# A change to a kernel

A Trainium2 kernel in raw Bass. Each change is traced through the code before it is run; then its result is given, and at the end why.

## The inputs

The reference program's inputs, by name, type and shape:

~~~text
x: float32 [3125, 32]
src: int32 [53125]
dst: int32 [53125]
edge_attr_32: float32 [53125, 32]
edge_attr_4: float32 [53125, 4]
L0_gnn_W1: float32 [32, 64]
L0_gnn_b1: float32 [64]
L0_gnn_W2: float32 [64, 256]
L0_gnn_b2: float32 [256]
L0_gnn_si_w0: float32 [8, 8]
L0_gnn_si_w1: float32 [8, 8]
L1_gnn_W1_l: float32 [32, 64]
L1_gnn_b1: float32 [64]
L1_gnn_W1_r: float32 [32, 64]
L1_gnn_W2_l: float32 [64, 32]
L1_gnn_b2: float32 [32]
L1_gnn_W2_r: float32 [64, 32]
~~~

## The kernel

This version passes the check below. Parts that the changes do not touch are left out, as marked.

~~~python
from contextlib import ExitStack
import numpy as np
import concourse.bass as bass
from concourse import mybir
from concourse.alu_op_type import AluOpType as ALU
F32 = mybir.dt.float32
I32 = mybir.dt.int32
I16 = mybir.dt.int16
BF16 = mybir.dt.bfloat16
F16 = mybir.dt.float16
U32 = mybir.dt.uint32
ACT = mybir.ActivationFunctionType
AX_X = mybir.AxisListType.X
NODES, EDGES, FEAT = 3125, 53125, 32
MUL = 8
HID0, HID1 = 64, 64
WCOLS = 4 * MUL * MUL
ALPHA, C110, SI_SCALE, EPS = 0.25, 1.0 / np.sqrt(3.0), 1.0 / np.sqrt(8.0), 1e-5
TILE = 125
BLOCKS = NODES // TILE
TILES = EDGES // TILE
GROUP = 5
GROUPS = TILES // GROUP
GEDGES = GROUP * TILE
WINDOW = 64
SHIFT = 6
BODY = 2
BODIES = GROUPS // BODY
USES = [(GROUPS + 1) // 2, GROUPS // 2]
PAIRS = GROUPS // 2
POOLED = PAIRS + 1
POOL_USES = [(POOLED + 1) // 2, POOLED // 2]
# ... lines 33 to 49 stand in the diff
    ident = np.eye(128, dtype=np.float32)
    iota = np.tile(np.arange(WINDOW, dtype=np.float32), (128, 1))
    fold = np.zeros((128, FEAT + 1), np.float32)
    fold[DEG, FEAT] = 1.0
    for o in range(MUL):
        fold[o, o] = fold[5 * MUL + o, o] = ALPHA
        for m in range(3):
# ... lines 57 to 63 stand in the diff
    ctx = ExitStack()
    with ctx:
        def sb(name, shape, dt=F32):
# ... lines 67 to 84 stand in the diff
        sage2_b = sb("sage2_b", [TILE, FEAT])
        src_all = sb("src_all", [TILE, TILES], U32)
        src_slot = [sb(f"src_slot{s}", [TILE, GROUP], U32) for s in range(2)]
        dst_raw = sb("dst_raw", [TILE, TILES], I32)
        dst_f = sb("dst_f", [TILE, TILES])
        dst_rel = sb("dst_rel", [TILE, TILES])
        dstg_raw = sb("dstg_raw", [GROUPS, GEDGES], I32)
        dstg_f = sb("dstg_f", [GROUPS, GEDGES])
        low_high = sb("low_high", [GROUPS, 3])
        diag = sb("diag", [GROUPS, 2, GROUPS])
        base0 = sb("base0", [128, 2, GROUPS])
        base = sb("base", [128, GROUPS])
        base_row = sb("base_row", [1, GROUPS], I32)
        span_f = sb("span_f", [1, 1])
        span_i = sb("span_i", [1, 1], I32)
        sh_all = sb("sh_all", [TILE, TILES, 4])
        shc_all = sb("shc_all", [TILE, TILES, 3])
        x = sb("x", [TILE, BLOCKS, FEAT])
        xc = sb("xc", [TILE, BLOCKS, FEAT])
        sq = sb("sq", [TILE, BLOCKS, FEAT])
# ... lines 105 to 116 stand in the diff
        dprod = sb("dprod", [TILE, GROUP, 3, MUL])
        z_av = [sb(f"z_av{s}", [TILE, GROUP, FEAT]) for s in range(2)]
# ... lines 119 to 125 stand in the diff
        src_b = sb("src_b", [TILE, TILES])
        key = sb("key", [TILE, TILES])
        inside = sb("inside", [TILE, TILES])
        pool_src = [sb(f"pool_src{s}", [TILE, GROUP], U32) for s in range(2)]
        pool_rows = [sb(f"pool_rows{s}", [TILE, GROUP, FEAT]) for s in range(2)]
        pool_hot = [sb(f"pool_hot{s}", [TILE, GROUP, WINDOW]) for s in range(2)]
        parts = sb("parts", [TILE, BLOCKS, 128], BF16)
        row_hot = sb("row_hot", [TILE, 2, GROUP, 128], BF16)
        column_hot = sb("column_hot", [TILE, 2, GROUP, COUNTS], BF16)
        counts = [sb(f"counts{s}", [128, COUNTS], F16) for s in range(2)]
        psum = ctx.enter_context(nc.psum_tensor("psum", [128, 8, BANK], F32))
        weights_ps = [psum[:TILE, 0:5, :].rearrange("p k n -> p (k n)")[:, s * GROUP * WCOLS:(s + 1) * GROUP * WCOLS]
                      .rearrange("p (t n) -> p t n", t=GROUP) for s in range(2)]
# ... lines 139 to 145 stand in the diff
        graph_in = sem("graph_in")
# ... lines 147 to 153 stand in the diff
        diag_summed = sem("diag_summed")
        var_ready = [sem(f"var_ready{k}") for k in range(2)]
        std_ready = [sem(f"std_ready{k}") for k in range(2)]
        h_ready = [sem(f"h_ready{k}") for k in range(2)]
        table_in = [sem(f"table_in{ph}") for ph in range(3)]
        h_turned = [sem(f"h_turned{k}") for k in range(2)]
# ... lines 160 to 168 stand in the diff
        y_ready = sem("y_ready")
        agg_turned = sem("agg_turned")
        out_ready = sem("out_ready")
        out_stored = sem("out_stored")
# ... lines 173 to 181 left out
        added = [sem(f"added{ph}") for ph in range(3)]
# ... lines 183 to 199 left out
        def passes(eng):
            eng.wait_ge(span_ready, 1)
            span = eng.value_load(span_i[0:1, 0:1], min_val=0, max_val=NODES - 1)
            return eng.snap((span >> SHIFT) + 1, min_val=1, max_val=(NODES - 1) // WINDOW + 1)
        def group_of(n0, u, i):
            return i, n0 + i, i % 2, u[i % 2] + i // 2, i >= 1, i >= 2
        def over_groups(eng, n_pass, lead, step, tail, begin=None):
            with eng.Fori(0, n_pass) as j:
                if begin is not None:
                    begin(j)
                n0 = eng.snap(j * GROUPS)
                u = [eng.snap(j * USES[s]) for s in range(2)]
                at = lambda i: (lambda k: group_of(n0, u, i + k) if 0 <= i + k < GROUPS else None)
                lead(at(0))
                for s in range(2):
                    step(at(s))
# ... lines 216 to 221 left out
                step(at(GROUPS - 1))
                tail(at(GROUPS), j)
        def nothing(group):
            pass
        def over_pairs(eng, n_pass, lead, step, tail, begin=None):
            with eng.Fori(0, n_pass) as j:
                if begin is not None:
                    begin(j)
                n0, c0, p0 = eng.snap(j * GROUPS), eng.snap(j * PAIRS), eng.snap(j * POOLED)
                u = [eng.snap(j * POOL_USES[s]) for s in range(2)]
                at = lambda m: (lambda k: (m + k, n0 + 2 * (m + k), c0 + (m + k), p0 + (m + k), (m + k) % 2,
                                           u[(m + k) % 2] + (m + k) // 2, m + k >= 1, m + k >= 2)
                                if m + k >= 0 else None)
                lead(at(0))
                for s in range(2):
                    step(at(s))
# ... lines 238 to 242 left out
                                             2 + s + k >= 1, 2 + s + k >= 2))
                tail(at(PAIRS), j)
        def of_block(t, b):
            return t[:, b:b + (TILE - 1) * BLOCKS + 1:BLOCKS]
# ... lines 247 to 264 stand in the diff
                i, n, s, use, _, third = group(0)
                if third:
                    sp.wait_ge(hid_summed, n - 1)
                sp.dma_start(ef[s][0:FEAT, :], ef_t_in[:, bass.ds(i * GEDGES, GEDGES)]).then_inc(ef_in[s], 16)
# ... lines 269 to 278 stand in the diff
                pool.wait_ge(src_copied, n + 1)
                if third:
                    pool.wait_ge(d_read, n - 1)
                    pool.wait_ge(factors_ready, n - 1)
                pool.wait_ge(table_in[0], 16)
                pool.nop(nofuse=True)
                for t in range(GROUP):
                    pool.indirect_dma_start(
                        out=gath[s][:, t, :], out_offset=None, in_=tables[0],
                        in_offset=bass.IndirectOffsetOnAxis(ap=src_slot[s][:, t:t + 1], axis=0),
                    ).then_inc(gathered[s], 16)
            def end(group, j):
                pool.wait_ge(added[0], (j + 1) * GROUPS)
            over_groups(pool, n_pass, nothing, gather, end)
            for ph in (1, 2):
                def gather_rows(pair, ph=ph):
# ... lines 295 to 298 left out
                    pool.wait_ge(table_in[ph], 16)
                    pool.nop(nofuse=True)
                    for t in range(GROUP):
                        pool.indirect_dma_start(
                            out=pool_rows[s][:, t, :], out_offset=None, in_=tables[ph],
                            in_offset=bass.IndirectOffsetOnAxis(ap=pool_src[s][:, t:t + 1], axis=0),
# ... lines 305 to 307 left out
                def end(pair, j, ph=ph):
                    gather_rows(pair(0))
                    pool.wait_ge(added[ph], (j + 1) * GROUPS)
# ... lines 311 to 316 stand in the diff
            act.dma_start(w2[0:HID0 + 1, :], w2_in).then_inc(par_in, 16)
            act.dma_start(sage1[:, :], sage1_in).then_inc(par_in, 16)
# ... lines 319 to 345 stand in the diff
                    act.wait_ge(gathered[s], use * (16 * GROUP))
                nc.scalar.copy(src_slot[s][:, :], src_all[:, bass.ds(i * GROUP, GROUP)]).then_inc(src_copied, 1)
            def relu(group):
# ... lines 349 to 352 left out
                for a, z, ps in hid_ps:
                    last = nc.scalar.activation(hid[s][0:HID0, a:z], ps, ACT.Relu, bias=b1[:, 0:1])
                last.then_inc(hid_ready, 1)
            def distances(to, i):
                for t in range(GROUP):
                    last = nc.scalar.activation(to[:, t, :], iota[:TILE, :], ACT.Abs,
                                                bias=dst_rel[:, bass.ds(i * GROUP + t, 1)])
                return last
            def one_hot(to, of):
                return nc.scalar.activation(to, of, ACT.Relu, bias=1.0, scale=-1.0)
            def group_one_hot(group):
# ... lines 364 to 370 left out
                one_hot(hot[s][:, :, :], distance[s][:, :, :]).then_inc(hot_ready, 1)
            def factors(group):
# ... lines 373 to 376 left out
                for t in range(GROUP):
                    nc.scalar.activation(z_av[s][:, t, :], gath[s][:, t, :], ACT.Copy,
                                         scale=sh_all[:, bass.ds(i * GROUP + t, 1), 0])
                nc.scalar.copy(z_sd[s][:, :, 0, :], gath[s][:, :, 0:MUL]).then_inc(factors_ready, 1)
# ... lines 381 to 392 left out
            def end(group, j):
                factors(group(-1))
                group_one_hot(group(-1))
# ... lines 396 to 403 stand in the diff
                    if third:
                        act.wait_ge(pool_in[ph - 1][s], use * (16 * GROUP))
                    nc.scalar.copy(pool_src[s][:, :], src_all[:, bass.ds(2 * m * GROUP, GROUP)]
# ... lines 407 to 416 left out
                def copy_counts(pair, ph=ph):
# ... lines 418 to 422 left out
                    nc.scalar.copy(counts[s][:, 0:first], psum[:, 4 * s, 0:first])
                    nc.scalar.copy(counts[s][:, first:].rearrange("p (k n) -> p k n", k=3),
                                   psum[:, 4 * s + 1:4 * s + 4, 0:rest]).then_inc(counts_ready[ph - 1], 1)
# ... lines 426 to 434 left out
                def end(pair, j, ph=ph):
                    copy_counts(pair(-1))
                    pool_one_hot(pair(0))
# ... lines 438 to 446 stand in the diff
                    act.wait_ge(y_ready, 1)
                    act.dma_start(tables[2].rearrange("(p b) f -> p b f", b=BLOCKS), h[:, :, :]).then_inc(table_in[2], 16)
            act.wait_ge(out_ready, 1)
# ... lines 450 to 455 stand in the diff
            def turn_h(k):
                pe.wait_ge(h_ready[k], 1)
# ... lines 458 to 464 stand in the diff
            pe.wait_ge(filled, 1)
            pe.wait_ge(h_t_ready[0], 1)
            for ph in range(3):
                def hidden(group):
# ... lines 469 to 472 left out
                    for a, z, ps in hid_ps:
                        last = nc.tensor.matmul(ps, w1[:, :], ef[s][:, a:z], start=True, stop=True)
                    last.then_inc(hid_summed, 1)
                def weights(group):
# ... lines 477 to 480 left out
                    for t in sorted(range(GROUP), key=lambda t: t == SHARED[s]):
                        if t == SHARED[s] and second:
                            pe.wait_ge(weights_read, n)
                        last = nc.tensor.matmul(weights_ps[s][:, t, :], hid[s][:, t * TILE:(t + 1) * TILE], w2[:, :],
                                                start=True, stop=True)
                    last.then_inc(weights_ready, 1)
                def window(group):
                    i, n, s, use, second, third = group
                    pe.wait_ge(msg_ready, n + 1)
                    pe.wait_ge(hot_ready, n + 1)
# ... lines 491 to 497 stand in the diff
                    pe.wait_ge(added[ph], (j + 1) * GROUPS)
                if ph == 0:
                    def ahead(group):
# ... lines 501 to 509 left out
                    with pe.Fori(0, n_pass) as j:
                        n0 = pe.snap(j * GROUPS)
                        u = [pe.snap(j * USES[s]) for s in range(2)]
                        at = lambda i: (lambda k: group_of(n0, u, i + k) if 0 <= i + k < GROUPS else None)
                        lead(at(0))
                        ahead(at(0))
# ... lines 516 to 518 left out
                                ahead(lambda k, s=s: (None, n + (s + k), (s + k) % 2,
                                                      u[(s + k) % 2] + b + (s + k) // 2, 2 + s + k >= 1, 2 + s + k >= 2))
                        ahead(at(GROUPS - 2))
# ... lines 522 to 540 stand in the diff
                        pe.wait_ge(edges_hot[ph - 1], counted * GROUP + (t + 1))
                        if t == 0 and third:
                            pe.wait_ge(added[ph], n - 2)
                        for k, (a, z) in enumerate(zip(COUNT_CUTS, COUNT_CUTS[1:])):
                            last = nc.tensor.matmul(psum[:, 4 * s + k, 0:z - a], row_hot[:, s, t, :],
                                                    column_hot[:, s, t, a:z], start=(t == 0), stop=(t == GROUP - 1))
                        last.then_inc(tile_counted[ph - 1], 1)
                    def counted_window(pair, ph=ph):
                        m, n, counted, _, s, _, _, _ = pair
                        pe.wait_ge(counts_ready[ph - 1], counted + 1)
                        for b in range(BLOCKS):
                            last = nc.tensor.matmul(counted_ps[s], parts[:, b, :],
                                                    counts[s][:TILE, b * WINDOW:(b + 1) * WINDOW],
                                                    start=(b == 0), stop=(b == BLOCKS - 1))
                        last.then_inc(summed[ph], 1)
                    def pooled_window(pair, ph=ph):
# ... lines 557 to 559 left out
                        for t in range(GROUP):
                            last = nc.tensor.matmul(pooled_ps[s], pool_rows[s][:, t, :], pool_hot[s][:, t, :],
                                                    start=(t == 0), stop=(t == GROUP - 1))
                        last.then_inc(summed[ph], 1)
# ... lines 564 to 569 left out
                    def end_pairs(pair, j, ph=ph):
                        counted_window(pair(-1))
                        pooled_window(pair(-1))
                        pe.wait_ge(added[ph], pair(0)[1] - 2)
                        pooled_window(pair(0))
# ... lines 575 to 587 stand in the diff
                                                    of_block(h1_t, b), sage2[:, :], start=True, stop=True)
                        last.then_inc(y_summed, 1)
                        pe.wait_ge(y_ready, 1)
# ... lines 591 to 597 stand in the diff
        def _(dve):
            vec = nc.vector
            steps = [0]
            def done(ins):
# ... lines 602 to 626 stand in the diff
            done(vec.tensor_tensor(low_high[:, 2:3], low_high[:, 1:2], low_high[:, 0:1], ALU.subtract))
# ... lines 628 to 646 stand in the diff
                done(vec.reciprocal(stat[:, 3, :], stat[:, 2, :]))
                done(vec.tensor_tensor(xc[:, :, :], xc[:, :, :], spread(stat[:, 3, :], FEAT), ALU.mult))
                if k == 0:
                    vec.tensor_scalar(h[:, :, 0:MUL], xc[:, :, 0:MUL], 0.0, None, ALU.max)
                    vec.tensor_scalar(h[:, :, MUL:FEAT].rearrange("p b (m i) -> p b m i", m=3),
                                      xc[:, :, MUL:FEAT].rearrange("p b (i m) -> p b m i", m=3), 0.0, None,
                                      ALU.max).then_inc(h_ready[k], 1)
                else:
                    vec.tensor_scalar(h[:, :, :], xc[:, :, :], 0.0, None, ALU.max).then_inc(h_ready[k], 1)
            def spread(a, n):
# ... lines 657 to 662 stand in the diff
                                  dst_f[:, :].rearrange("p (g t) -> p g t", t=GROUP), ALU.subtract)
                vec.tensor_copy(base_row[:, :], base[0:1, :]).then_inc(base_ready[ph], 1)
                dve.wait_ge(base_ready[ph], j * 2 + 1)
            def move_windows(ph, j):
                dve.wait_ge(added[ph], (j + 1) * GROUPS)
                vec.tensor_scalar(base[:, :], base[:, :], float(WINDOW), float(NODES), ALU.add,
                                  ALU.min).then_inc(base_ready[ph], 1)
                dve.wait_ge(base_ready[ph], j * 2 + 2)
            def add_window(ph, group, sums, behind=False):
                i, n, s, use, _, _ = group
                at = dve.value_load(base_row[0:1, bass.ds(i, 1)], min_val=0, max_val=NODES)
# ... lines 674 to 681 stand in the diff
                dve.wait_ge(gathered[s], (use + 1) * (16 * GROUP))
                vec.tensor_tensor(dprod[:, :, :, :], gath[s][:, :, MUL:FEAT].rearrange("p t (m i) -> p t m i", m=3),
                                  shc.unsqueeze(3).to_broadcast([TILE, GROUP, 3, MUL]), ALU.mult).then_inc(d_read, 1)
            def sum_factor_d(group):
                i, n, s, use, _, _ = group
                dve.wait_ge(d_read, n + 1)
                vec.tensor_reduce(z_sd[s][:, :, 1, :], dprod[:, :, :, :].rearrange("p t m i -> p t i m"), AX_X,
                                  ALU.add).then_inc(d_ready, 1)
            def products(group):
# ... lines 691 to 695 left out
                vec.tensor_tensor(prod[:, :, 0, :, :], w[:, :, 0:64].rearrange("p t (i o) -> p t i o", i=MUL),
                                  z_av[s][:, :, 0:MUL].unsqueeze(3).to_broadcast([TILE, GROUP, MUL, MUL]), ALU.mult)
                vec.tensor_tensor(
                    prod[:, :, 1:4, :, :].rearrange("p t m i o -> p t (m i) o"),
                    w[:, :, 64:128].rearrange("p t (m n) -> p t m n", m=1).to_broadcast([TILE, GROUP, 3, 64]),
                    z_av[s][:, :, MUL:FEAT].unsqueeze(3).to_broadcast([TILE, GROUP, 3 * MUL, MUL]), ALU.mult)
                vec.tensor_tensor(prod[:, :, 4:6, :, :].rearrange("p t c i o -> p t (c i) o"),
                                  w[:, :, 128:256].rearrange("p t (i o) -> p t i o", o=MUL),
                                  z_sd[s][:, :, :, :].rearrange("p t c i -> p t (c i)").unsqueeze(3)
                                  .to_broadcast([TILE, GROUP, 2 * MUL, MUL]), ALU.mult).then_inc(weights_read, 1)
            def sum_products(group):
# ... lines 707 to 710 left out
                vec.tensor_reduce(msg[s][:, :, 0:SUMS].rearrange("p t (c o) -> p t c o", c=UNITS),
                                  prod[:, :, :, :, :].rearrange("p t c i o -> p t c o i"), AX_X,
                                  ALU.add).then_inc(products_summed, 1)
            def times_sh1(group):
                i, n, s, use, _, _ = group
                dve.wait_ge(products_summed, n + 1)
                vec.tensor_tensor(msg[s][:, :, SUMS:SH_SUMS].rearrange("p t (m o) -> p t m o", m=3),
                                  msg[s][:, :, 4 * MUL:5 * MUL].unsqueeze(2).to_broadcast([TILE, GROUP, 3, MUL]),
                                  sh_all[:, bass.ds(i * GROUP, GROUP), 1:4].unsqueeze(3)
                                  .to_broadcast([TILE, GROUP, 3, MUL]), ALU.mult).then_inc(msg_ready, 1)
            def messages(group):
                sum_factor_d(group(0))
                if group(-2) is not None:
                    add_window(0, group(-2), acc)
# ... lines 725 to 730 left out
            for ph in range(3):
                sums = acc if ph == 0 else stack if ph == 1 else acc
                done(vec.tensor_copy(base[:, :], base0[:, 0, :]))
                if ph == 0:
# ... lines 735 to 738 left out
                    def end(group, j):
                        add_window(0, group(-2), acc)
                        times_sh1(group(-1))
# ... lines 742 to 747 stand in the diff
                    done(vec.tensor_scalar(src_p[:, :], src_p[:, :], ROUND, None, ALU.subtract))
# ... lines 749 to 756 stand in the diff
                    steps[0] += 1
                    last.then_inc(step_dve, 1)
                    dve.wait_ge(step_dve, steps[0])
                    layernorm_relu(1)
                    vec.reciprocal(inv[:, :], degree[:, :]).then_inc(inv_ready, 1)
                else:
                    high, mid, low = (parts[:, :, k * FEAT:(k + 1) * FEAT] for k in range(PARTS))
                    done(vec.tensor_copy(high, h[:, :, :]))
                    done(vec.tensor_tensor(xc[:, :, :], h[:, :, :], high, ALU.subtract))
                    done(vec.tensor_copy(mid, xc[:, :, :]))
                    vec.tensor_tensor(low, xc[:, :, :], mid, ALU.subtract).then_inc(parts_ready[ph - 1], 1)
                    def add_pair_window(pair, pooled, ph=ph, sums=sums):
                        m, n, _, _, s, _, second, _ = pair
                        at = dve.value_load(base_row[0:1, bass.ds(2 * m + (1 - pooled), 1)], min_val=0, max_val=NODES)
                        dve.wait_ge(summed[ph], n + (1 + pooled))
# ... lines 772 to 778 stand in the diff
                        for t in range(GROUP):
                            if third:
                                dve.wait_ge(tile_counted[ph - 1], counted * GROUP + (t + 1 - 2 * GROUP))
                            e = (2 * m + 1) * GROUP + t
                            vec.tensor_scalar(row_hot[:, s, t, 0:TILE], columns[:TILE, 0:TILE],
                                              src_p[:, bass.ds(e, 1)], None, ALU.is_equal)
                            vec.tensor_scalar(column_hot[:, s, t, :], columns[:TILE, :],
                                              key[:, bass.ds(e, 1)], None, ALU.is_equal).then_inc(edges_hot[ph - 1], 1)
# ... lines 787 to 789 left out
                    def begin(j, ph=ph):
# ... lines 791 to 794 left out
                        vec.tensor_scalar(inside[:, :], dst_rel[:, :], -float(WINDOW), None, ALU.is_gt)
                        key_done(vec.tensor_tensor(key[:, :], src_b[:, :], dst_rel[:, :], ALU.subtract), 1)
                        key_done(vec.tensor_tensor(key[:, :], key[:, :], inside[:, :], ALU.mult), 2)
                        key_done(vec.tensor_scalar(inside[:, :], dst_rel[:, :], 0.0, None, ALU.is_le), 3)
                        key_done(vec.tensor_tensor(key[:, :], key[:, :], inside[:, :], ALU.mult), 4)
                        key_done(vec.tensor_scalar(key[:, :], key[:, :], -1.0, None, ALU.add), 5)
                    def end(pair, j, ph=ph):
# ... lines 802 to 804 left out
                        last_at = dve.value_load(base_row[0:1, GROUPS - 1:GROUPS], min_val=0, max_val=NODES)
                        dve.wait_ge(summed[ph], (j + 1) * GROUPS)
                        dve.wait_ge(added[ph], pair(0)[1])
                        to = sums[0:FEAT, bass.ds(last_at, WINDOW)]
# ... lines 809 to 819 stand in the diff
                            y = psum[:TILE, k, 0:(z - a) * 2 * FEAT].rearrange("p (b f) -> p b f", f=2 * FEAT)
                            vec.tensor_copy(h[:, a:z, :], y[:, :, 0:FEAT])
                            last = vec.tensor_tensor(x[:, a:z, :], x[:, a:z, :], y[:, :, FEAT:2 * FEAT], ALU.add)
                        done(last)
                        vec.tensor_tensor(x[:, :, :], x[:, :, :],
                                          sage2_b[:, :].unsqueeze(1).to_broadcast([TILE, BLOCKS, FEAT]),
                                          ALU.add).then_inc(y_ready, 1)
                    else:
# ... lines 828 to 836 stand in the diff
    from concourse.bass_utils import run_bass_kernel_spmd as _run
    a = {k: np.asarray(v) for k, v in inputs.items()}
    order = [0, 2, 1, 3]
    w2 = np.concatenate([a["L0_gnn_W2"], a["L0_gnn_b2"][None]], axis=0).reshape(HID0 + 1, 4, MUL * MUL)[:, order]
    laid = {
# ... lines 842 to 844 left out
        "dst_groups": a["dst"].reshape(GROUPS, GEDGES),
        "ef_t": a["edge_attr_32"].T,
        "sh": a["edge_attr_4"].reshape(TILES, TILE, 4).transpose(1, 0, 2),
        "w1": a["L0_gnn_W1"], "b1": a["L0_gnn_b1"].reshape(HID0, 1), "w2": w2.reshape(HID0 + 1, WCOLS),
        "si0": a["L0_gnn_si_w0"], "si1": a["L0_gnn_si_w1"],
        "sage1": np.concatenate([a["L1_gnn_W1_l"]] * PARTS + [a["L1_gnn_W1_r"]], axis=0),
        "sage1_b": a["L1_gnn_b1"].reshape(HID1, 1),
        "sage2": np.concatenate([a["L1_gnn_W2_l"], a["L1_gnn_W2_r"]], axis=1),
        "sage2_b": a["L1_gnn_b2"].reshape(1, FEAT),
        "const": constants(),
        "columns": np.arange(COUNTS, dtype=np.int16).reshape(1, COUNTS),
# ... lines 856 to 858 left out
    for name, v in laid.items():
        v = np.ascontiguousarray(v)
        arrays[f"in_{name}_dram"] = v
        args.append(nc.dram_tensor(f"in_{name}_dram", v.shape, mybir.dt.from_np(v.dtype), kind="ExternalInput").ap())
    args.append(nc.dram_tensor("out_dram", (NODES, FEAT), F32, kind="ExternalOutput").ap())
# ... lines 864 to 866 left out
~~~

## The check

Each version is built for the chip and then run in the instruction-level simulator with its race detector on. The run must end, and the outputs must be finite and agree with the reference within bounds. A version can fail by a data race, a semaphore race, a deadlock, NaN or inf, wrong values, a read of memory that it has not written, or a refusal by the build. The simulator fills memory that was never written with NaN and refuses most reads of bytes that still belong to an earlier tile.

## Change 1, to the kernel above

~~~diff
--- before.py
+++ after.py
@@ -33,17 +33,17 @@
 COUNTS = BLOCKS * WINDOW
 COUNT_CUTS = [0, 7 * WINDOW, 13 * WINDOW, 19 * WINDOW, COUNTS]
 PARTS = 3
-SUM_ROWS = PARTS * FEAT
 ROUND = float(3 << 22)
 assert BLOCKS * TILE == NODES and TILES * TILE == EDGES and GROUPS * GROUP == TILES
 assert GROUPS == BODIES * BODY + 1 and PAIRS % 2 == 0 and WINDOW == 1 << SHIFT
 UNITS = 6
 SUMS = UNITS * MUL
 SH_SUMS = SUMS + 3 * MUL
-DEG = 96
+DEG = SH_SUMS
+ROWS = PARTS * FEAT
 ACC = NODES + WINDOW
 OUT0 = FEAT + 1
-OUT0_BLOCKS = 15
+OUT0_BLOCKS = 13
 CHUNK = 500
 BANK = 512
 def constants():
@@ -57,7 +57,7 @@
             fold[(1 + m) * MUL + o, MUL + 3 * o + m] = ALPHA
             fold[SUMS + m * MUL + o, MUL + 3 * o + m] = ALPHA
     parts_sum = np.zeros((128, FEAT), np.float32)
-    parts_sum[:SUM_ROWS] = np.tile(np.eye(FEAT, dtype=np.float32), (PARTS, 1))
+    parts_sum[:ROWS] = np.tile(np.eye(FEAT, dtype=np.float32), (PARTS, 1))
     return np.concatenate([ident, iota, fold, parts_sum], axis=1)
 def gnn(nc, x_in, src_in, dst_tiles_in, dst_groups_in, ef_t_in, sh_in, w1_in, b1_in, w2_in, si0_in, si1_in,
         sage1_in, sage1_b_in, sage2_in, sage2_b_in, const_in, columns_in, out):
@@ -67,18 +67,20 @@
             return ctx.enter_context(nc.sbuf_tensor(name, shape, dt))
         def sem(name):
             return ctx.enter_context(nc.semaphore(name))
+        inv_row = nc.dram_tensor("inv_row", (1, NODES), F32, kind="Internal").ap()
         tables = [nc.dram_tensor(f"table{ph}", (NODES, FEAT), F32, kind="Internal").ap() for ph in range(3)]
         const = sb("const", [128, 128 + WINDOW + OUT0 + FEAT])
         ident, iota = const[:, 0:128], const[:, 128:128 + WINDOW]
         fold = const[:, 128 + WINDOW:128 + WINDOW + OUT0]
-        parts_sum = const[0:SUM_ROWS, 128 + WINDOW + OUT0:]
+        parts_sum = const[0:ROWS, 128 + WINDOW + OUT0:]
         columns = sb("columns", [128, COUNTS], I16)
         ones = sb("ones", [128, 128])
         eps = sb("eps", [128, 1])
+        eps_root = sb("eps_root", [128, 1])
         w1 = sb("w1", [128, HID0])
         b1 = sb("b1", [HID0, 1])
         w2 = sb("w2", [128, WCOLS])
-        si = sb("si", [FEAT, FEAT])
+        si = fold[ROWS:128, 0:FEAT]
         sage1 = sb("sage1", [128, HID1])
         sage1_b = sb("sage1_b", [HID1, 1])
         sage2 = sb("sage2", [HID1, 2 * FEAT])
@@ -105,12 +107,11 @@
         h = sb("h", [TILE, BLOCKS, FEAT])
         stat = sb("stat", [TILE, 4, BLOCKS])
         acc = sb("acc", [128, ACC])
-        h_t = sb("h_t", [HID1, NODES])
-        h1_t = h_t
+        h1_t = sb("h1_t", [HID1, NODES])
         stack = sb("stack", [128, ACC])
         degree = sb("degree", [TILE, BLOCKS])
         inv = sb("inv", [TILE, BLOCKS])
-        inv_deg = sb("inv_deg", [SUM_ROWS, NODES])
+        inv_deg = sb("inv_deg", [ROWS, NODES])
         gath = [sb(f"gath{s}", [TILE, GROUP, FEAT]) for s in range(2)]
         ef = [sb(f"ef{s}", [128, GEDGES]) for s in range(2)]
         hid = [sb(f"hid{s}", [128, GEDGES]) for s in range(2)]
@@ -119,7 +120,7 @@
         z_sd = [sb(f"z_sd{s}", [TILE, GROUP, 2, MUL]) for s in range(2)]
         distance = [sb(f"distance{s}", [TILE, GROUP, WINDOW]) for s in range(2)]
         prod = sb("prod", [TILE, GROUP, UNITS, MUL, MUL])
-        msg = [sb(f"msg{s}", [TILE, GROUP, 128]) for s in range(2)]
+        msg = [sb(f"msg{s}", [TILE, GROUP, ROWS]) for s in range(2)]
         hot = [sb(f"hot{s}", [TILE, GROUP, WINDOW]) for s in range(2)]
         src_f = sb("src_f", [TILE, TILES])
         src_p = sb("src_p", [TILE, TILES])
@@ -139,7 +140,7 @@
         SHARED = [GROUP - 1, 0]
         FIRST = (GROUP - 1) * TILE
         hid_ps = [(0, FIRST, psum[:HID0, 5, 0:FIRST]), (FIRST, GEDGES, psum[:HID0, 6, 0:TILE])]
-        window_ps = [psum[:, 7, 0:WINDOW]] * 2
+        window_ps = psum[0:ROWS, 7, 0:WINDOW]
         counted_ps = [psum[:, 4 * s, 0:WINDOW] for s in range(2)]
         pooled_ps = [psum[:FEAT, 4 * s + 1, 0:WINDOW] for s in range(2)]
         const_in_s = sem("const_in_s")
@@ -147,7 +148,8 @@
         x_in_s = sem("x_in_s")
         par_in = sem("par_in")
         filled = sem("filled")
-        si_zeroed = sem("si_zeroed")
+        groups_in = sem("groups_in")
+        eps_ready = sem("eps_ready")
         zeroed = sem("zeroed")
         span_ready = sem("span_ready")
         diag_ready = sem("diag_ready")
@@ -160,9 +162,9 @@
         h_t_ready = [sem(f"h_t_ready{k}") for k in range(2)]
         out0_summed = sem("out0_summed")
         inv_ready = sem("inv_ready")
-        inv_turned = sem("inv_turned")
-        inv_deg_ready = sem("inv_deg_ready")
-        mean_ready = [sem(f"mean_ready{k}") for k in range(2)]
+        inv_stored = sem("inv_stored")
+        inv_deg_in = sem("inv_deg_in")
+        mean_ready = sem("mean_ready")
         sage1_summed = sem("sage1_summed")
         h1_ready = sem("h1_ready")
         y_summed = sem("y_summed")
@@ -247,18 +249,18 @@
         block = ctx.enter_context(nc.Block())
         @block.sync
         def _(sp):
+            sp.dma_start(x[:, :, :], x_in.rearrange("(p b) f -> p b f", b=BLOCKS)).then_inc(x_in_s, 16)
+            sp.dma_start(dstg_raw[:, :], dst_groups_in).then_inc(groups_in, 16)
             sp.dma_start(const[:, :], const_in).then_inc(const_in_s, 16)
-            sp.dma_start(dstg_raw[:, :], dst_groups_in).then_inc(graph_in, 16)
-            sp.dma_start(x[:, :, :], x_in.rearrange("(p b) f -> p b f", b=BLOCKS)).then_inc(x_in_s, 16)
+            sp.dma_start(src_all[:, :], src_in.bitcast(U32)).then_inc(graph_in, 16)
             sp.dma_start(dst_raw[:, :], dst_tiles_in).then_inc(graph_in, 16)
-            sp.dma_start(src_all[:, :], src_in.bitcast(U32)).then_inc(graph_in, 16)
             sp.dma_start(sh_all[:, :, :], sh_in).then_inc(graph_in, 16)
-            sp.dma_start(columns[:, :], columns_in.broadcast_to([128, COUNTS])).then_inc(par_in, 16)
-            sp.wait_ge(si_zeroed, 1)
+            sp.wait_ge(const_in_s, 16)
             sp.dma_start(si[0:MUL, 0:MUL], si0_in).then_inc(par_in, 16)
             for m in range(3):
                 sp.dma_start(si[MUL * (m + 1):MUL * (m + 2), MUL + m:MUL + m + 3 * MUL - 2:3], si1_in,
                              allow_slow_non_contiguous=True).then_inc(par_in, 16)
+            sp.dma_start(columns[:, :], columns_in.broadcast_to([128, COUNTS])).then_inc(par_in, 16)
             n_pass = passes(sp)
             sp.wait_ge(zeroed, 1)
             def load_edges(group):
@@ -269,10 +271,25 @@
             def end(group, j):
                 sp.wait_ge(added[0], (j + 1) * GROUPS)
             over_groups(sp, n_pass, nothing, load_edges, end)
+            sp.wait_ge(inv_ready, 1)
+            sp.dma_start(inv_row.rearrange("o (p b) -> (o p) b", b=BLOCKS), inv[:, :]).then_inc(inv_stored, 16)
+            sp.wait_ge(inv_stored, 16)
+            sp.wait_ge(table_in[1], 16)
+            sp.dma_start(inv_deg[:, :], inv_row.broadcast_to([ROWS, NODES])).then_inc(inv_deg_in, 16)
             sp.wait_ge(out_stored, 16)
         @block.gpsimd
         def _(pool):
-            nc.gpsimd.memset(si[:, :], 0.0).then_inc(si_zeroed, 1)
+            gps = nc.gpsimd
+            gps.memset(eps[:, :], EPS).then_inc(eps_ready, 1)
+            gps.memset(ones[:, :], 1.0)
+            gps.memset(w1[:, :], 0.0)
+            gps.memset(ef[0][:, :], 0.0)
+            gps.memset(ef[1][:, :], 0.0)
+            gps.memset(w2[:, :], 0.0).then_inc(zeroed, 1)
+            for s in range(2):
+                gps.memset(msg[s][:, :, DEG:ROWS], 1.0)
+                gps.memset(hid[s][:, :], 1.0)
+            gps.memset(acc[:, :], 0.0).then_inc(filled, 1)
             n_pass = passes(pool)
             def gather(group):
                 i, n, s, use, _, third = group(0)
@@ -311,6 +328,8 @@
                 over_pairs(pool, n_pass, nothing, step, end)
         @block.scalar
         def _(act):
+            act.wait_ge(eps_ready, 1)
+            nc.scalar.activation(eps_root[:, :], eps[:, :], ACT.Sqrt)
             act.wait_ge(zeroed, 1)
             act.dma_start(w1[0:FEAT, :], w1_in).then_inc(par_in, 16)
             act.dma_start(b1[:, :], b1_in).then_inc(par_in, 16)
@@ -319,27 +338,25 @@
             act.dma_start(sage1_b[:, :], sage1_b_in).then_inc(par_in, 16)
             act.dma_start(sage2[:, :], sage2_in).then_inc(par_in, 16)
             act.dma_start(sage2_b[:, :], sage2_b_in.broadcast_to([TILE, FEAT])).then_inc(par_in, 16)
-            act.wait_ge(filled, 1)
-            def turned_out(to):
-                rows = to.shape[0]
-                to = to.rearrange("f (p b) -> f b p", b=BLOCKS)
-                for c in range(0, BLOCKS, 4):
-                    w = min(4, BLOCKS - c)
-                    last = nc.scalar.copy(to[:, c:c + w, :],
-                                          psum[:rows, c // 4, 0:w * TILE].rearrange("f (b p) -> f b p", b=w))
-                return last
             def std_and_table(k):
                 act.wait_ge(var_ready[k], 1)
                 nc.scalar.activation(stat[:, 2, :], stat[:, 1, :], ACT.Sqrt, bias=eps[:TILE, :],
                                      scale=1.0 / FEAT).then_inc(std_ready[k], 1)
                 act.wait_ge(h_ready[k], 1)
                 act.dma_start(tables[k].rearrange("(p b) f -> p b f", b=BLOCKS), h[:, :, :]).then_inc(table_in[k], 16)
-                act.wait_ge(h_turned[k], 1)
-                turned_out(h_t[0:FEAT, :] if k == 0 else stack[SUM_ROWS:128, 0:NODES]).then_inc(h_t_ready[k], 1)
+                if k == 0:
+                    act.wait_ge(filled, 1)
+                to = (acc, stack)[k][ROWS:128, 0:NODES].rearrange("f (p b) -> f b p", b=BLOCKS)
+                for c in range(0, BLOCKS, 4):
+                    w = min(4, BLOCKS - c)
+                    act.wait_ge(h_turned[k], c // 4 + 1)
+                    last = nc.scalar.copy(to[:, c:c + w, :],
+                                          psum[:FEAT, c // 4, 0:w * TILE].rearrange("f (b p) -> f b p", b=w))
+                last.then_inc(h_t_ready[k], 1)
             std_and_table(0)
             n_pass = passes(act)
             act.wait_ge(par_in, 16 * 12)
-            act.wait_ge(graph_in, 64)
+            act.wait_ge(graph_in, 48)
             def copy_src(group):
                 i, n, s, use, _, third = group
                 if third:
@@ -396,8 +413,6 @@
                 act.wait_ge(added[0], (j + 1) * GROUPS)
             over_groups(act, n_pass, lead, ahead, end, begin)
             std_and_table(1)
-            act.wait_ge(inv_turned, 1)
-            turned_out(inv_deg[:, :]).then_inc(inv_deg_ready, 1)
             for ph in (1, 2):
                 def copy_pool_src(pair, ph=ph):
                     m, n, _, pooled, s, use, _, third = pair
@@ -438,9 +453,9 @@
                     act.wait_ge(added[ph], (j + 1) * GROUPS)
                 over_pairs(act, n_pass, lead, step, end, begin)
                 if ph == 1:
-                    act.wait_ge(sage1_summed, 1)
                     for k, a in enumerate(range(0, NODES, CHUNK)):
                         w = min(CHUNK, NODES - a)
+                        act.wait_ge(sage1_summed, k + 1)
                         last = nc.scalar.activation(h1_t[:, a:a + w], psum[:HID1, k, 0:w], ACT.Relu,
                                                     bias=sage1_b[:, 0:1])
                     last.then_inc(h1_ready, 1)
@@ -450,6 +465,7 @@
             act.dma_start(out.rearrange("(p b) f -> p b f", b=BLOCKS), h[:, :, :]).then_inc(out_stored, 16)
         @block.tensor
         def _(pe):
+            pe.wait_ge(zeroed, 1)
             pe.wait_ge(diag_ready, 1)
             nc.tensor.matmul(psum[:, 7, 0:2 * GROUPS], ones[0:GROUPS, :], diag[:, :, :], start=True,
                              stop=True).then_inc(diag_summed, 1)
@@ -458,7 +474,8 @@
                 for b in range(BLOCKS):
                     last = nc.tensor.transpose(psum[:FEAT, b // 4, (b % 4) * TILE:(b % 4 + 1) * TILE], h[:, b, :],
                                                ident[:TILE, :TILE])
-                last.then_inc(h_turned[k], 1)
+                    if b % 4 == 3 or b == BLOCKS - 1:
+                        last.then_inc(h_turned[k], 1)
             turn_h(0)
             n_pass = passes(pe)
             pe.wait_ge(par_in, 16 * 12)
@@ -491,7 +508,7 @@
                     if second:
                         pe.wait_ge(added[0], n)
                     for t in range(GROUP):
-                        last = nc.tensor.matmul(window_ps[s], msg[s][:, t, :], hot[s][:, t, :],
+                        last = nc.tensor.matmul(window_ps, msg[s][:, t, :], hot[s][:, t, :],
                                                 start=(t == 0), stop=(t == GROUP - 1))
                     last.then_inc(summed[0], 1)
                 def end(group, j, ph=ph):
@@ -522,19 +539,13 @@
                         ahead(at(GROUPS - 1))
                         end(None, j)
                     for b in range(BLOCKS):
-                        to = psum[:TILE, b // OUT0_BLOCKS, (b % OUT0_BLOCKS) * OUT0:(b % OUT0_BLOCKS + 1) * OUT0]
-                        nc.tensor.matmul(to, of_block(acc, b), fold, start=True, stop=False)
-                        last = nc.tensor.matmul(to[:, 0:FEAT], of_block(h_t[0:FEAT, :], b), si[:, :], start=False, stop=True)
-                    last.then_inc(out0_summed, 1)
+                        last = nc.tensor.matmul(psum[:TILE, b // OUT0_BLOCKS, (b % OUT0_BLOCKS) * OUT0:
+                                                     (b % OUT0_BLOCKS + 1) * OUT0],
+                                                of_block(acc, b), fold, start=True, stop=True)
+                        if b in (OUT0_BLOCKS - 1, BLOCKS - 1):
+                            last.then_inc(out0_summed, 1)
                     turn_h(1)
                     pe.wait_ge(h_t_ready[1], 1)
-                    pe.wait_ge(inv_ready, 1)
-                    for b in range(BLOCKS):
-                        last = nc.tensor.matmul(psum[:SUM_ROWS, b // 4, (b % 4) * TILE:(b % 4 + 1) * TILE],
-                                                inv[:, b:b + 1].to_broadcast([TILE, SUM_ROWS]), ident[:TILE, :TILE],
-                                                start=True, stop=True)
-                    last.then_inc(inv_turned, 1)
-                    pe.wait_ge(inv_deg_ready, 1)
                 else:
                     def count_tile(pair, t, ph=ph):
                         m, n, counted, _, s, _, _, third = pair
@@ -575,13 +586,12 @@
                         pe.wait_ge(added[ph], (j + 1) * GROUPS)
                     pe.wait_ge(parts_ready[ph - 1], 1)
                     over_pairs(pe, n_pass, nothing, step, end_pairs)
-                    pe.wait_ge(mean_ready[ph - 1], 1)
                     if ph == 1:
                         for k, a in enumerate(range(0, NODES, CHUNK)):
                             w = min(CHUNK, NODES - a)
-                            last = nc.tensor.matmul(psum[:HID1, k, 0:w], sage1[:, :], stack[:, a:a + w], start=True,
-                                                    stop=True)
-                        last.then_inc(sage1_summed, 1)
+                            pe.wait_ge(mean_ready, k + 1)
+                            nc.tensor.matmul(psum[:HID1, k, 0:w], sage1[:, :], stack[:, a:a + w], start=True,
+                                             stop=True).then_inc(sage1_summed, 1)
                         pe.wait_ge(h1_ready, 1)
                         for b in range(BLOCKS):
                             last = nc.tensor.matmul(psum[:TILE, b // 8, (b % 8) * 2 * FEAT:(b % 8 + 1) * 2 * FEAT],
@@ -591,7 +601,7 @@
                     else:
                         for b in range(BLOCKS):
                             last = nc.tensor.matmul(psum[:TILE, b // 16, (b % 16) * FEAT:(b % 16 + 1) * FEAT],
-                                                    of_block(acc[0:SUM_ROWS, :], b), parts_sum, start=True,
+                                                    of_block(acc[0:ROWS, :], b), parts_sum, start=True,
                                                     stop=True)
                         last.then_inc(agg_turned, 1)
         @block.vector
@@ -602,25 +612,8 @@
                 steps[0] += 1
                 ins.then_inc(step_dve, 1)
                 dve.wait_ge(step_dve, steps[0])
-            vec.memset(w1[:, :], 0.0)
-            for s in range(2):
-                vec.memset(ef[s][:, :], 0.0)
-            vec.memset(w2[:, :], 0.0).then_inc(zeroed, 1)
-            vec.memset(eps[:, :], EPS)
-            vec.memset(ones[:, :], 1.0)
-            vec.memset(acc[:, :], 0.0)
-            vec.memset(stack[0:SUM_ROWS, :], 0.0)
-            vec.memset(parts[:, :, SUM_ROWS:128], 0.0)
-            vec.memset(row_hot[:, :, :, TILE:128], 0.0)
-            for s in range(2):
-                vec.memset(msg[s][:, :, SH_SUMS:DEG], 0.0)
-                vec.memset(msg[s][:, :, DEG:128], 1.0)
-                done(vec.memset(hid[s][HID0:128, :], 0.0))
-                last = vec.memset(hid[s][HID0:HID0 + 1, :], 1.0)
-            last.then_inc(filled, 1)
             dve.wait_ge(const_in_s, 16)
-            dve.wait_ge(const_in_s, 16)
-            dve.wait_ge(graph_in, 64)
+            dve.wait_ge(groups_in, 16)
             done(vec.tensor_copy(dstg_f[:, :], dstg_raw[:, :]))
             vec.tensor_reduce(low_high[:, 0:1], dstg_f[:, :], AX_X, ALU.min)
             done(vec.tensor_reduce(low_high[:, 1:2], dstg_f[:, :], AX_X, ALU.max))
@@ -628,19 +621,10 @@
             vec.tensor_scalar(diag[:, 0, :], ident[:GROUPS, :GROUPS], low_high[:, 0:1], None, ALU.mult)
             vec.tensor_scalar(diag[:, 1, :], ident[:GROUPS, :GROUPS], low_high[:, 2:3], None,
                               ALU.mult).then_inc(diag_ready, 1)
-            dve.wait_ge(diag_summed, 1)
-            done(vec.tensor_copy(base0[:, :, :], psum[:, 7, 0:2 * GROUPS].rearrange("p (k g) -> p k g", k=2)))
-            done(vec.tensor_reduce(span_f[:, :], base0[0:1, 1, :], AX_X, ALU.max))
-            vec.tensor_copy(span_i[:, :], span_f[:, :]).then_inc(span_ready, 1)
-            vec.tensor_copy(dst_f[:, :], dst_raw[:, :])
-            vec.tensor_scalar(shc_all[:, :, :], sh_all[:, :, 1:4], float(C110), None, ALU.mult)
-            dve.wait_ge(par_in, 16 * 12)
-            done(vec.tensor_scalar(si[:, :], si[:, :], float(SI_SCALE), None, ALU.mult))
             def layernorm_relu(k):
                 done(vec.tensor_reduce(stat[:, 0, :], x[:, :, :], AX_X, ALU.add))
                 done(vec.tensor_scalar(stat[:, 0, :], stat[:, 0, :], 1.0 / FEAT, None, ALU.mult))
-                done(vec.tensor_tensor(xc[:, :, :], x[:, :, :], stat[:, 0, :].broadcast_to_dim(FEAT)
-                                       if False else spread(stat[:, 0, :], FEAT), ALU.subtract))
+                done(vec.tensor_tensor(xc[:, :, :], x[:, :, :], spread(stat[:, 0, :], FEAT), ALU.subtract))
                 done(vec.tensor_tensor(sq[:, :, :], xc[:, :, :], xc[:, :, :], ALU.mult))
                 vec.tensor_reduce(stat[:, 1, :], sq[:, :, :], AX_X, ALU.add).then_inc(var_ready[k], 1)
                 dve.wait_ge(std_ready[k], 1)
@@ -657,6 +641,16 @@
                 return a.unsqueeze(2).to_broadcast([a.shape[0], a.shape[1], n])
             dve.wait_ge(x_in_s, 16)
             layernorm_relu(0)
+            dve.wait_ge(diag_summed, 1)
+            done(vec.tensor_copy(base0[:, :, :], psum[:, 7, 0:2 * GROUPS].rearrange("p (k g) -> p k g", k=2)))
+            done(vec.tensor_reduce(span_f[:, :], base0[0:1, 1, :], AX_X, ALU.max))
+            vec.tensor_copy(span_i[:, :], span_f[:, :]).then_inc(span_ready, 1)
+            dve.wait_ge(graph_in, 48)
+            vec.tensor_copy(dst_f[:, :], dst_raw[:, :])
+            vec.tensor_scalar(shc_all[:, :, :], sh_all[:, :, 1:4], float(C110), None, ALU.mult)
+            dve.wait_ge(par_in, 16 * 12)
+            done(vec.tensor_scalar(si[:, :], si[:, :], float(SI_SCALE), None, ALU.mult))
+            dve.wait_ge(filled, 1)
             n_pass = passes(dve)
             def place_windows(ph, j):
                 vec.tensor_tensor(dst_rel[:, :].rearrange("p (g t) -> p g t", t=GROUP), spread(base[:TILE, :], GROUP),
@@ -674,8 +668,8 @@
                 dve.wait_ge(summed[ph], n + 1)
                 if behind:
                     dve.wait_ge(added[ph], n)
-                to = sums[:, bass.ds(at, WINDOW)]
-                vec.tensor_tensor(to, to, window_ps[s], ALU.add).then_inc(added[ph], 1)
+                to = sums[0:ROWS, bass.ds(at, WINDOW)]
+                vec.tensor_tensor(to, to, window_ps, ALU.add).then_inc(added[ph], 1)
             def factor_d(group):
                 i, n, s, use, _, _ = group
                 shc = shc_all[:, bass.ds(i * GROUP, GROUP), :]
@@ -742,6 +736,9 @@
                         add_window(0, group(-1), acc, behind=True)
                         move_windows(0, j)
                     over_groups(dve, n_pass, lead, messages, end, begin)
+                    vec.memset(stack[0:ROWS, :], 0.0)
+                    vec.memset(parts[:, :, ROWS:128], 0.0)
+                    vec.memset(row_hot[:, :, :, TILE:128], 0.0)
                     done(vec.tensor_copy(src_f[:, :], src_all[:, :].bitcast(I32)))
                     done(vec.tensor_scalar(src_p[:, :], src_f[:, :], 1.0 / BLOCKS, 0.5 / BLOCKS - 0.5, ALU.mult, ALU.add))
                     done(vec.tensor_scalar(src_p[:, :], src_p[:, :], ROUND, None, ALU.add))
@@ -749,8 +746,8 @@
                     done(vec.tensor_scalar(src_b[:, :], src_p[:, :], -float(BLOCKS), None, ALU.mult))
                     done(vec.tensor_tensor(src_b[:, :], src_f[:, :], src_b[:, :], ALU.add))
                     done(vec.tensor_scalar(src_b[:, :], src_b[:, :], float(WINDOW), 1.0, ALU.mult, ALU.add))
-                    dve.wait_ge(out0_summed, 1)
                     for k, (a, z) in enumerate(((0, OUT0_BLOCKS), (OUT0_BLOCKS, BLOCKS))):
+                        dve.wait_ge(out0_summed, k + 1)
                         got = psum[:TILE, k, 0:(z - a) * OUT0].rearrange("p (b f) -> p b f", f=OUT0)
                         last = vec.tensor_tensor(x[:, a:z, :], x[:, a:z, :], got[:, :, 0:FEAT], ALU.add)
                         vec.tensor_scalar(degree[:, a:z], got[:, :, FEAT], 1.0, None, ALU.max)
@@ -772,7 +769,7 @@
                         if second or pooled:
                             dve.wait_ge(added[ph], n + pooled)
                         to, window = (sums[0:FEAT, bass.ds(at, WINDOW)], pooled_ps[s]) if pooled else (
-                            sums[0:SUM_ROWS, bass.ds(at, WINDOW)], counted_ps[s][0:SUM_ROWS, :])
+                            sums[0:ROWS, bass.ds(at, WINDOW)], counted_ps[s][0:ROWS, :])
                         vec.tensor_tensor(to, to, window, ALU.add).then_inc(added[ph], 1)
                     def step(pair, ph=ph):
                         m, n, counted, _, s, _, _, third = pair(0)
@@ -809,11 +806,13 @@
                         vec.tensor_tensor(to, to, pooled_ps[PAIRS % 2], ALU.add).then_inc(added[ph], 1)
                         move_windows(ph, j)
                     over_pairs(dve, n_pass, nothing, step, end, begin)
-                    dve.wait_ge(inv_deg_ready, 1)
-                    vec.tensor_tensor(sums[0:SUM_ROWS, 0:NODES], sums[0:SUM_ROWS, 0:NODES], inv_deg[:, :],
-                                      ALU.mult).then_inc(mean_ready[ph - 1], 1)
                     if ph == 1:
-                        vec.memset(acc[0:SUM_ROWS, :], 0.0)
+                        dve.wait_ge(inv_deg_in, 16)
+                        for a in range(0, NODES, CHUNK):
+                            z = min(a + CHUNK, NODES)
+                            vec.tensor_tensor(stack[0:ROWS, a:z], stack[0:ROWS, a:z], inv_deg[:, a:z],
+                                              ALU.mult).then_inc(mean_ready, 1)
+                        vec.memset(acc[0:ROWS, :], 0.0)
                         dve.wait_ge(y_summed, 1)
                         for k, a in enumerate(range(0, BLOCKS, 8)):
                             z = min(a + 8, BLOCKS)
@@ -828,9 +827,9 @@
                         dve.wait_ge(agg_turned, 1)
                         dve.wait_ge(table_in[2], 16)
                         for k, (a, z) in enumerate(((0, 16), (16, BLOCKS))):
-                            last = vec.tensor_tensor(h[:, a:z, :], x[:, a:z, :],
-                                                     psum[:TILE, k, 0:(z - a) * FEAT].rearrange(
-                                                         "p (b f) -> p b f", f=FEAT), ALU.add)
+                            done(vec.tensor_tensor(h[:, a:z, :], psum[:TILE, k, 0:(z - a) * FEAT].rearrange(
+                                "p (b f) -> p b f", f=FEAT), spread(inv[:, a:z], FEAT), ALU.mult))
+                            last = vec.tensor_tensor(h[:, a:z, :], x[:, a:z, :], h[:, a:z, :], ALU.add)
                         last.then_inc(out_ready, 1)
 def kernel(**inputs):
     import concourse.bacc as _bacc
~~~

### Trace

1. The diff in order.
 - Constants: `DEG` 96→72, `ROWS`=96, `OUT0_BLOCKS` 15→13.
 - `si` becomes `fold[96:128, 0:32]`; `h_t` goes and its rows move into `acc[96:128]`; `h1_t` gets its own buffer; `inv_row` (DRAM) and `eps_root` are new; `msg` narrows to 96.
 - `window_ps` becomes 96 rows of bank 7.
 - Semaphores: `groups_in`, `eps_ready`, `inv_stored`, `inv_deg_in` and a single `mean_ready`.
 - SP loads are reordered, and SP gains an `inv` round trip through DRAM.
 - Startup memsets move to GpSimd; those of `stack`, `parts` and `row_hot` move later on the vector queue.
 - `h_turned`, `out0_summed`, `sage1_summed` and `mean_ready` are handed over piecewise.
 - Vector: the span computation follows the first layernorm; phase 2 multiplies by `inv` after the final matmul.

2. Row layout. `SH_SUMS` is 48+24=72, so `fold[72, FEAT]=1` picks the degree. `gps.memset(msg[s][:, :, DEG:ROWS], 1.0)` makes message columns 72..95 one. Accumulator rows 73..95 repeat the degree, but their fold rows are zero. Rows 96..127 carry h, and fold rows 96..127 carry `si`, with column 32 zero. The one 128-row matmul therefore gives the old two-matmul sum.

3. Can the `si` DMAs be overwritten by the const load, or race with readers of `const`? `sp.wait_ge(const_in_s, 16)` precedes them. Vector and PE read `ident`, columns 0..127, at that time; `si` starts at column 192, so the bytes are disjoint. Zeros between the blocks come from `fold = np.zeros`. Scaling follows `dve.wait_ge(par_in, 16 * 12)`: SP issues 1+3+1 and ACT 7, which is 12. PE reads fold only after `added[0]`, later on the vector queue.

4. Load counts. `graph_in` now has src, dst_raw and sh: 48, matching both printed waits. `dstg_raw` has `groups_in` at 16. `x` keeps its own semaphore. Each wait needs the full sum of its semaphore's DMAs, so partial engine counts cannot satisfy it early; the Trainium skill's DMA page warns that only the full count means landed.

5. GpSimd memsets. Does `zeroed` on the `w2` memset cover `ones`, `w1` and `ef`? The Trainium skill's GPSIMD page says consecutive Pool instructions are no barrier between cores, but completion needs all eight cores, and its TensorE page calls GPSIMD strict FIFO per Q7. Each core reaches its share of `w2` after its earlier shares, so the increment covers them. The same holds for `filled` on `acc`, covering `msg` and `hid`. No memset there reads another's output, and none touches PSUM.

6. Consumers of those memsets. SP waits `zeroed` before loading `ef`; ACT before the `w1` and `w2` DMAs; PE before reading `ones`. ACT waits `filled` inside `std_and_table(0)` before writing `acc[96:128]`, hence before any `hid` write. Vector waits `filled` before its first `msg` or `acc` write, and PE keeps `pe.wait_ge(filled, 1)`. `eps` has `eps_ready`. `hid` rows 65..127 are 1 rather than 0, but `w2` rows 65..127 stay zero; row 64 is the bias one.

7. Startup cycle? Vector: `diag_ready`, then layernorm, then `diag_summed`. PE: `zeroed`, `diag_ready`, matmul, then `h_ready[0]`. ACT: `var_ready[0]`, table DMA, `filled`, `h_turned`. GpSimd waits on nothing before the fills. No edge returns, so no cycle forms. `spread` is defined before `layernorm_relu(0)` is called.

8. Bank 7 holds the diag sums longer. `turn_h(0)` writes banks 24//4=6 at most. The window matmul needs `msg_ready`, which vector issues after copying `base0`. That closes the overwrite question.

9. `h_turned` increments at b=3, 7, 11, 15, 19, 23 and 24: seven. ACT waits c//4+1, which is 1 for c=0, 4 for c=12, 7 for c=24. PE is then writing a later bank than the one ACT reads. Phase-0 hidden matmuls wait `h_t_ready[0]`, and phase-1 counts follow `h_t_ready[1]`, whose wait is retained.

10. After GpSimd's `filled` memset, `acc` has two writers: ACT on rows 96..127, vector on `sums[0:ROWS, ...]`. They are disjoint by partition. PE reads both after `h_t_ready[0]` and the printed `pe.wait_ge(added[ph], (j + 1) * GROUPS)`. `of_block` reaches column 24+124·25=3124, inside the h rows written.

11. `out0`: 13·33=429 columns in bank 0, 12·33=396 in bank 1. Increments at b=12 and b=24 match waits 1 and 2. Vector reads bank 0 while PE fills bank 1. Each matmul is its own group with `start=True`, so clearing bits in the bank loses no data. `turn_h(1)` rewrites the banks only after `h_ready[1]`, issued after vector's reads.

12. Late memsets of `stack[0:ROWS]`, `parts` and `row_hot` precede several `done` calls on the same queue; vector is FIFO and the waits on later completions cover them. ACT's `stack[96:128]` is disjoint. PE sees `parts` through `parts_ready` and the hots through `edges_hot`.

13. The `inv` trip: `inv_ready`, store, `inv_stored` 16, `table_in[1]` 16, broadcast load, `inv_deg_in` 16, vector multiply. ACT issues table 1 after `h_ready[1]`, which depends on none of these. Flat order p·25+b is the node order of `stack`. All 96 rows are loaded. The removed `inv_turned` waits leave with their PSUM use.

14. Sage chunks: seven, the last 125 wide. Before them `move_windows` waits for every `added`, so the multiply reads finished sums. PE waits `mean_ready` k+1 and writes bank k; ACT waits `sage1_summed` k+1 and reads bank k. Vector works on other columns meanwhile. `h1_ready` follows the last, before the y matmuls reuse banks 0..3.

15. Phase 2 lost its `mean_ready` wait. Could PE read `acc` before the last add? `end_pairs` prints `pe.wait_ge(added[ph], (j + 1) * GROUPS)`, reached only at the last vector add, which also reads bank 1. The sums and the PSUM reuse are both ordered.

16. Final arithmetic: summing parts and then scaling by `inv[p, b]` equals scaling each column first. The multiply has one PSUM input and one SBUF input; `done` separates it from the add that reads `h`. `table_in[2]` protects the overwrite of `h`, and `out_ready` is on the last add.

17. Legality and space: ACT writes partitions 96..127 from 0..31, one quadrant; vector's `si` scaling stays at 96. `h1_t` replaces `h_t` at equal size, `si` goes and `msg` shrinks, so SBUF falls. Semaphores swap five for five.

18. No fault was found. The riskiest access is PE's phase-2 read of `acc`, closed by the `added[ph]` wait in `end_pairs`; next is the joint `acc` buffer, closed by `filled` and disjoint rows. The version should pass; the remaining doubt is in omitted lines.

Verdict before the run: it passes the check (chance of passing: 88 in 100).

### Result

The version passed the check.

## Why change 1 passed

A near version failed with a data race:

~~~text
RaceCondition: Single-core race (core 0)
READ(ones) without proper synchronization with prior op WRITE(ones) which is Pool instruction #10, but this READ is only synchronized with Pool instructions through #9.
Prior Instruction I-141 :  PL Memset out=[dt.float32@ones_set:[[128, 128], [1, 128]]] mode=Const constant=1065353216 
Current Instruction I-1463 :  PE Matmult wait:S[diag_ready]>=1 out=[dt.float32@psum_set+3584:[[4096, 128], [1, 170]]] in=[dt.float32@diag_set:[[170, 85], [1, 170]], dt.float32@ones_set:[[128, 85], [1, 128]]] start_tensor_calc=True stop_tensor_calc=True tile_size=(128, 128) tile_position=(0, 0)  update:S[diag_summed]++1
~~~

From that version to this one:

~~~diff
--- before.py
+++ after.py
@@ -282,9 +282,9 @@
             gps = nc.gpsimd
             gps.memset(eps[:, :], EPS).then_inc(eps_ready, 1)
+            gps.memset(ones[:, :], 1.0)
             gps.memset(w1[:, :], 0.0)
             gps.memset(ef[0][:, :], 0.0)
             gps.memset(ef[1][:, :], 0.0)
             gps.memset(w2[:, :], 0.0).then_inc(zeroed, 1)
-            gps.memset(ones[:, :], 1.0)
             for s in range(2):
                 gps.memset(msg[s][:, :, DEG:ROWS], 1.0)
@@ -466,4 +466,5 @@
         @block.tensor
         def _(pe):
+            pe.wait_ge(zeroed, 1)
             pe.wait_ge(diag_ready, 1)
             nc.tensor.matmul(psum[:, 7, 0:2 * GROUPS], ones[0:GROUPS, :], diag[:, :, :], start=True,
@@ -612,4 +613,13 @@
                 ins.then_inc(step_dve, 1)
                 dve.wait_ge(step_dve, steps[0])
+            dve.wait_ge(const_in_s, 16)
+            dve.wait_ge(groups_in, 16)
+            done(vec.tensor_copy(dstg_f[:, :], dstg_raw[:, :]))
+            vec.tensor_reduce(low_high[:, 0:1], dstg_f[:, :], AX_X, ALU.min)
+            done(vec.tensor_reduce(low_high[:, 1:2], dstg_f[:, :], AX_X, ALU.max))
+            done(vec.tensor_tensor(low_high[:, 2:3], low_high[:, 1:2], low_high[:, 0:1], ALU.subtract))
+            vec.tensor_scalar(diag[:, 0, :], ident[:GROUPS, :GROUPS], low_high[:, 0:1], None, ALU.mult)
+            vec.tensor_scalar(diag[:, 1, :], ident[:GROUPS, :GROUPS], low_high[:, 2:3], None,
+                              ALU.mult).then_inc(diag_ready, 1)
             def layernorm_relu(k):
                 done(vec.tensor_reduce(stat[:, 0, :], x[:, :, :], AX_X, ALU.add))
@@ -632,13 +642,4 @@
             dve.wait_ge(x_in_s, 16)
             layernorm_relu(0)
-            dve.wait_ge(const_in_s, 16)
-            dve.wait_ge(groups_in, 16)
-            done(vec.tensor_copy(dstg_f[:, :], dstg_raw[:, :]))
-            vec.tensor_reduce(low_high[:, 0:1], dstg_f[:, :], AX_X, ALU.min)
-            done(vec.tensor_reduce(low_high[:, 1:2], dstg_f[:, :], AX_X, ALU.max))
-            done(vec.tensor_tensor(low_high[:, 2:3], low_high[:, 1:2], low_high[:, 0:1], ALU.subtract))
-            vec.tensor_scalar(diag[:, 0, :], ident[:GROUPS, :GROUPS], low_high[:, 0:1], None, ALU.mult)
-            vec.tensor_scalar(diag[:, 1, :], ident[:GROUPS, :GROUPS], low_high[:, 2:3], None,
-                              ALU.mult).then_inc(diag_ready, 1)
             dve.wait_ge(diag_summed, 1)
             done(vec.tensor_copy(base0[:, :, :], psum[:, 7, 0:2 * GROUPS].rearrange("p (k g) -> p k g", k=2)))
~~~

The easiest place to break is the first matmul, which reads `ones`. GpSimd now fills `ones`, while `diag_ready` is raised by vector, so `pe.wait_ge(diag_ready, 1)` does not by itself order that fill. Two lines do: `gps.memset(ones[:, :], 1.0)` stands before the `w2` memset that carries `zeroed`, and PE opens with `pe.wait_ge(zeroed, 1)`.

The near version had neither. Its `ones` memset followed the `zeroed` increment, and PE waited on `diag_ready` alone. The message names that pair: I-141, Pool instruction #10, against the matmul I-1463, ordered only through #9. The partial cover likely came through ACT: `diag_ready` then followed `layernorm_relu(0)`, which needs `std_ready`, which ACT raises after its own `zeroed` wait.

This version raises `diag_ready` before the layernorm, so that indirect path is gone and the direct PE wait is needed. Moving the memset alone would not restore it (not run).

The rule comes from the message: a read must be synchronized with the prior write. The Trainium skill's GPSIMD page adds that completion needs all eight cores, and its TensorE page that each Q7 is strict FIFO, so `zeroed` covers `ones`. The simulator pass does not prove the chip.

The trace in hindsight. Steps 5 and 6 decided it: `zeroed` covers the earlier `ones` memset, and PE takes that wait before reading `ones`. Step 7 gave the matching order, with `diag_ready` ahead of the layernorm. The near version's run confirms that this was a real risk, although step 18 ranked the phase-2 read of `acc` as riskier.

Recounted: 12 `par_in` increments, 48 on `graph_in`, seven `h_turned` increments, 429 and 396 columns, seven chunks with the last 125 wide, five semaphores out and five in.

The result settles, for the simulator, step 18's doubt about omitted lines.

To carry over. When a fill moves to another engine, check that every reader waits, directly or through another engine, on an increment carried by that fill, by a later compute instruction or by a drain on the filling engine, and recheck readers that were ordered only through a third engine when a hand-over such as `diag_ready` moves earlier.
